# A change to a kernel

A Trainium2 kernel in raw Bass. Each change is traced through the code before it is run; then its result is given, and at the end why.

## The kernel

This version passes the check below. Parts that the changes do not touch are left out, as marked.

~~~python
import itertools
from contextlib import ExitStack
import concourse.bass as bass
from concourse import mybir
ALU = mybir.AluOpType
ACT = mybir.ActivationFunctionType
AX = mybir.AxisListType
F32 = mybir.dt.float32
BF16 = mybir.dt.bfloat16
I32 = mybir.dt.int32
U32 = mybir.dt.uint32
P = 128
PAIR = 16
# ... lines 14 to 19 stand in the diff
EPS = 1e-5
def gnn_kernel(nc, x, src, dst, etype, eweight, W_rel, b_rel, W_loop, W_gat, attn_l, attn_r, b_gat,
               W_fuse, b_fuse, W_gate, b_gate, out):
    N, D = x.shape
    E = src.shape[0]
    L, R = W_rel.shape[0], W_rel.shape[1]
    H, DH = attn_l.shape[1], attn_l.shape[2]
    assert D == P and H * DH == D
    T = -(-N // P)
    NP_ = T * P
    EP = 125
    EC = E // EP
    assert EP * EC == E
    ROW = 2 * D + H
    NULL = NP_ * R
# ... lines 35 to 41 stand in the diff
    ZW = D + H + H + D
    HB = 25
    assert EC % (3 * HB) == 0 and T % 2 == 1
    RC = R // 4
    assert RC * D == 512
    LO = 64
    HI = NP_ // LO
    CLS = P
# ... lines 50 to 55 stand in the diff
    assert ROUNDS % 2 == 1 and T % 2 == 1 and T > ROUNDS + 10
    assert HI == 2 * T and T <= HB
    with ExitStack() as ctx:
        def sb(name, shape, dt=F32):
            return ctx.enter_context(nc.sbuf_tensor(name, shape, dt))
        def ps(name, shape):
            return ctx.enter_context(nc.psum_tensor(name, shape, F32))
        def sem(name):
            return ctx.enter_context(nc.semaphore(name))
# ... lines 65 to 75 stand in the diff
        lower = sb("lower", [P, P])
        lo_to_node = [[sb(f"lo_to_node{c}{o}", [P, P]) for o in range(2)] for c in range(2)]
# ... lines 78 to 87 stand in the diff
        attn_tmp = sb("attn_tmp", [P, D])
        wfuse = sb("wfuse", [P, 2, D])
        wgate = sb("wgate", [P, D])
        brel = sb("brel", [P, L])
# ... lines 92 to 99 left out
        meta = sb("meta", [P, T + 1, META])
        hT = [sb(f"hT{i}", [P, P]) for i in range(2)]
        rows = [sb(f"rows{i}", [P, R, ROW]) for i in range(2)]
        degree = sb("degree", [P, T])
        before = sb("before", [P, T])
# ... lines 105 to 121 left out
        tile_slots_f = sb("tile_slots_f", [T, 1])
        tile_slots = sb("tile_slots", [1, T], I32)
        FLAT = 17 * ROW
        late = sb("late", [P, 2 * FLAT])
# ... lines 126 to 139 left out
                 for j in range(3)]
        oh_cls = scratch[:, 0:CLS * T // 2].bitcast(BF16).rearrange("p (v t) -> p v t", t=T)
# ... lines 142 to 149 stand in the diff
        sort_key = sb("sort_key", [EP, 1], U32)
        sort_val = sb("sort_val", [EP, 1], I32)
# ... lines 152 to 163 left out
        slots = {b: home.rearrange("p (k f) -> p k f", f=ROW) for b, home in homes.items()}
# ... lines 165 to 167 left out
        def weighted(b, lo, hi):
            return slots[b][:, lo:hi, D:ROW].rearrange("p k (h e) -> p k h e", e=EX)
        def logits_of(b, lo, hi):
            return slots[b][:, lo:hi, D + DH:ROW:EX]
        stage_head = sb("stage_head", [P, PAIR], U32)
# ... lines 173 to 178 stand in the diff
        blk_start_u = sb("blk_start_u", [P, 1], U32)
        blk_f = sb("blk_f", [P, 2, ELL])
        er_cur = sb("er_cur", [P, 1, H])
        raw = sb("raw", [P, 17, H])
        leaky = sb("leaky", [P, 17, H])
# ... lines 184 to 193 left out
        hgT = sb("hgT", [P, P])
# ... lines 195 to 201 stand in the diff
        nv = sb("newton", [P, 2])
        nv_i = sb("newton_i", [P, 1], I32)
# ... lines 204 to 206 left out
        ps_cnt = ps("ps_cnt", [P, 512])
# ... lines 208 to 233 left out
        s_saved = [sem(f"rows{i}_saved") for i in range(2)]
# ... lines 235 to 264 left out
        s_slots_f = sem("slots_by_tile_ready")
        s_slots_ps = sem("slots_by_tile_in_one_row")
        s_slots = sem("tile_slots_ready")
        s_ell = [sem(f"ell_of_tiles_{t0}_to_{t1 - 1}_gathered") for t0, t1 in ELL_CHUNKS]
        s_ell_ok = sem("ell_ready")
        s_stored = sem("rows_stored")
# ... lines 271 to 280 left out
        s_head = sem("first_pair_staged")
        s_mid = sem("middle_staged")
        s_tail = sem("tail_staged")
        s_staged = sem("hub_indices_staged")
        s_blk = sem("block_step")
        s_landed = {b: sem(f"slots_{b}_landed") for b in ("H", "M1", "T", "M2")}
# ... lines 287 to 289 left out
        s_raw = sem("raw_logits_ready")
        s_leaky = sem("leaky_ready")
# ... lines 292 to 308 left out
        s_norm = sem("norm_step")
# ... lines 310 to 315 stand in the diff
            return ap.rearrange("p (f o) -> p f o", o=1).to_broadcast([ap.shape[0], ap.shape[1], n])
        def counter(eng, name, value):
            reg = eng.alloc_register(name)
            eng.reg_mov(reg, value)
            return reg
        def load_slots(eng, t):
            n = eng.value_load(tile_slots[0:1, bass.ds(t, 1)], min_val=PAIR, max_val=E)
            pairs = eng.alloc_register(f"pairs_{nc.next_id()}")
            in_first = eng.alloc_register(f"in_first_{nc.next_id()}")
# ... lines 325 to 331 left out
        def hub_blocks(eng, pairs):
# ... lines 333 to 336 left out
            eng.reg_sub(blocks, pairs, 1)
            eng.reg_alu(blocks, blocks, (BLOCK // PAIR).bit_length() - 1, ALU.logical_shift_right)
            def groups_of_block():
                eng.reg_alu(now, left, BLOCK // PAIR, ALU.min)
# ... lines 341 to 346 stand in the diff
            sp.dma_start(dst_i[:], dst.rearrange("(p c) -> p c", p=EP)).then_inc(s_dload, 16)
            for l in range(L):
                sp.dma_start(wz[:, l, 0:D + H].rearrange("p (h e) -> p h e", e=EX)[:, :, 0:DH],
                             W_gat[l].rearrange("d (h c) -> d h c", h=H)).then_inc(s_wload, 16)
            sp.dma_start(wz[:, :, D + 2 * H:ZW], W_loop.rearrange("l d o -> d l o")).then_inc(s_wload, 16)
# ... lines 352 to 362 left out
            sp.dma_start(src_i[:], src.rearrange("(p c) -> p c", p=EP)).then_inc(s_eload, 16)
            sp.dma_start(typ_i[:], etype.rearrange("(p c) -> p c", p=EP)).then_inc(s_eload, 16)
            sp.dma_start(dst_next[0:EP - 1, :], dst[1:1 + (EP - 1) * EC].rearrange("(p c) -> p c", p=EP - 1)
                         ).then_inc(s_eload, 16)
            sp.dma_start(dst_next[EP - 1:EP, 0:EC - 1],
                         dst[(EP - 1) * EC + 1:E].rearrange("(p c) -> p c", p=1)).then_inc(s_eload, 16)
            sp.dma_start(dst_next[EP - 1:EP, EC - 1:EC],
                         dst[E - 1:E].rearrange("(p c) -> p c", p=1)).then_inc(s_eload, 16)
            sp.dma_start(ew[:], eweight.rearrange("(p c) -> p c", p=EP)).then_inc(s_ewload, 16)
            load_x(ROUNDS, T - 1, s_xload[1])
            sp.wait_ge(s_const, 2)
            sp.dma_start(meta_nat[0:N - (T - 1) * P, T - 1, M_X:M_ELL], x[(T - 1) * P:N, :]).then_inc(s_xload[2], 16)
            n_rows = counter(sp, "sp_rows", 2)
            def save_rows(t, k):
                to = table[0][bass.ds(t * (P * R), P * R), :].rearrange("(p r) f -> p (r f)", r=R)
                sp.wait_ge(s_rows, n_rows)
                sp.reg_add(n_rows, n_rows, 1)
                sp.dma_start(to, rows[k][:].rearrange("p r f -> p (r f)")).then_inc(s_saved[k], 16)
            with sp.Fori(0, T // 2) as i:
                save_rows(2 * i, 0)
                save_rows(2 * i + 1, 1)
            save_rows(T - 1, 0)
# ... lines 385 to 390 stand in the diff
            g.memset(meta_nat[:, T - 1, :], 0.0).then_inc(s_const, 1)
            g.memset(ones[:], 1.0).then_inc(s_const, 1)
            pool.wait_ge(s_const, 2)
            g.affine_select(out=ident[:], in_=ones[:], pattern=[[-1, P]], compare_op=ALU.is_equal, fill=0.0,
                            base=0, channel_multiplier=1).then_inc(s_const, 1)
            g.affine_select(out=upper[:], in_=ones[:], pattern=[[1, P]], compare_op=ALU.is_gt, fill=0.0,
                            base=0, channel_multiplier=-1).then_inc(s_const, 1)
            g.affine_select(out=lower[:], in_=ones[:], pattern=[[-1, P]], compare_op=ALU.is_gt, fill=0.0,
                            base=0, channel_multiplier=1).then_inc(s_const, 1)
            for c in range(2):
                for o in range(2):
                    g.affine_select(out=lo_to_node[c][o][:], in_=ones[:], pattern=[[-2, P]], compare_op=ALU.is_equal,
# ... lines 403 to 409 stand in the diff
            g.memset(null_row[:], 0.0).then_inc(s_const, 1)
            pool.wait_ge(s_const, CONSTS - 3)
            g.memset(null_row[:, D + DH:ROW:EX], NEG).then_inc(s_const, 1)
            g.iota(meta_nat[:, :, M_ID], [[P, T]], base=0, channel_multiplier=1,
                   allow_small_or_imprecise_dtypes=True).then_inc(s_const, 1)
            g.memset(meta_nat[:, 0:T - 1, 3], 0.0).then_inc(s_const, 1)
# ... lines 416 to 422 stand in the diff
                           ).then_inc(s_edge_saved, 16)
            pool.dma_start(wfuse[:], W_fuse.rearrange("(k d) o -> d k o", k=2)).then_inc(s_bload, 16)
            pool.dma_start(wgate[:], W_gate[0:D, :]).then_inc(s_bload, 16)
            for l in range(L):
# ... lines 427 to 438 left out
            with pool.If(bad > 0):
# ... lines 440 to 445 left out
                pool.dma_start(edge_rows_raw[:].rearrange("(p c) o -> p (c o)", p=EP),
                               edge_rows[0:E, :].rearrange("(p c) o -> p (c o)", p=EP)).then_inc(s_copy, 16)
# ... lines 448 to 450 left out
                with pool.Fori(0, EC) as c:
                    at = c * EP
                    pool.dma_start(sort_key[:], edge_cells[bass.ds(at, EP), :].bitcast(U32)).then_inc(s_sort_ld, 16)
                    pool.dma_start(sort_val[:], edge_rows_raw[bass.ds(at, EP), :]).then_inc(s_sort_ld, 16)
                    pool.dma_start(sort_keys[:], edge_cells[bass.ds(at, EP), :].bitcast(U32).rearrange("c o -> o c")
                                   .to_broadcast([EP, EP])).then_inc(s_sort_ld, 16)
# ... lines 457 to 509 left out
            at = counter(pool, "pool_at", 0)
# ... lines 511 to 531 left out
            def hub_indices(stage, K):
                pool.reg_add(at_now, at, 0)
                here = pool.snap(at_now, min_val=0, max_val=ELL - K)
                g.tensor_copy(stage.bitcast(I32), ell_hub[:, bass.ds(here, K)]).then_inc(s_staged, 1)
# ... lines 536 to 538 left out
            def next_block(t, first):
                def done():
                    pool.wait_ge(s_blk, n_blk)
                    pool.reg_add(n_blk, n_blk, 1)
                with pool.If(first):
                    g.tensor_copy(blk_start[:], meta[:, bass.ds(t, 1), M_START]).then_inc(s_blk, 1)
                    done()
                    g.tensor_copy(blk_left[:], meta[:, bass.ds(t, 1), M_CNT]).then_inc(s_blk, 1)
                    done()
                g.tensor_scalar(blk_start[:], blk_start[:], float(BLOCK), float(E), ALU.add, ALU.min
                                ).then_inc(s_blk, 1)
                done()
                g.tensor_scalar(blk_left[:], blk_left[:], -float(BLOCK), None, ALU.add).then_inc(s_blk, 1)
                done()
                g.tensor_copy(blk_start_u[:], blk_start[:]).then_inc(s_blk, 1)
                done()
                pool.indirect_dma_start(
                    out=ell_hub[:], out_offset=None, in_=edge_rows[:],
                    in_offset=bass.IndirectOffsetOnAxis(ap=blk_start_u[:], axis=0)).then_inc(s_blk_ld, 16)
                pool.wait_ge(s_blk_ld, 16)
                pool.wait_ge(s_acc, n_group)
                pool.wait_ge(s_stored, n_stored_pool)
                with pool.If(first):
                    pool.inc_swdge_sem([s_landed["M2"], s_blk_ld], [16 * PAIR, 16], mode="sub")
# ... lines 563 to 569 stand in the diff
                g.tensor_tensor(blk_f[:, 0], blk_f[:, 0], blk_f[:, 1], ALU.mult).then_inc(s_blk, 1)
                done()
                g.tensor_scalar(ell_hub[:], blk_f[:, 0], float(NULL), None, ALU.add).then_inc(s_blk, 1)
                done()
            def store_tile(l, nth=None):
# ... lines 575 to 582 left out
                pool.indirect_dma_start(
                    out=table[(l + 1) % 2][0:NP_ * R, :].rearrange("(n r) f -> n (r f)", r=R),
                    out_offset=bass.IndirectOffsetOnAxis(ap=stage_id[:], axis=0),
                    in_=rows[0][:].rearrange("p r f -> p (r f)"), in_offset=None).then_inc(s_stored, 16)
                pool.reg_add(n_stored_pool, n_stored_pool, 16)
            def store_result(t):
                pool.wait_ge(s_yo, t + 1)
                pool.indirect_dma_start(
                    out=out, out_offset=bass.IndirectOffsetOnAxis(ap=id_u[:, t:t + 1], axis=0),
                    in_=yo[:, t, :], in_offset=None, bounds_check=N - 1, oob_is_err=False).then_inc(s_out, 16)
            def tile(l, t):
                n, pairs, in_first = load_slots(pool, t)
                pool.wait_ge(s_head, n_tile)
                free("H")
                gather(l, "H", stage_head)
                if l < L - 1:
                    with pool.If(t > 1):
                        store_tile(l)
                with pool.If(in_first > 1):
                    pool.wait_ge(s_mid, n_tile)
                    free("M1")
                    gather(l, "M1", stage_mid[:, 0:PAIR])
                    with pool.If(in_first > 2):
                        free("M2")
                        gather(l, "M2", stage_mid[:, PAIR:2 * PAIR])
                        with pool.If(in_first > 3):
                            free("M1")
                            gather(l, "M1", stage_mid[:, 2 * PAIR:3 * PAIR])
                pool.wait_ge(s_tail, n_tile)
                pool.reg_add(n_tile, n_tile, 1)
                with pool.If(pairs > BLOCK // PAIR):
                    blocks, groups_of_block = hub_blocks(pool, pairs)
                    with pool.Fori(0, blocks) as b:
                        next_block(t, b < 1)
                        pool.reg_mov(at, 0)
                        with pool.Fori(0, groups_of_block()):
                            free("M2")
                            hub_indices(stage_hub[:], PAIR)
                            gather(l, "M2", stage_hub)
                    hub_indices(stage_tail[:], PAIR - 1)
                with pool.If(bits(pool, n, PAIR - 1) > 0):
                    free("T")
                    gather_tail(l, n, PAIR // 2)
# ... lines 626 to 640 left out
        def _(act):
# ... lines 642 to 676 left out
            for t in range(T):
# ... lines 678 to 680 left out
                s.activation(meta[:, t, M_ER:META], ps_er[t % 2], ACT.Copy).then_inc(s_er, 1)
            n_g = counter(act, "act_group", 1)
            n_e = counter(act, "act_epi", 1)
            def group():
                act.wait_ge(s_logit, n_g)
                s.activation(wgt[:, :, :, 0], logit[:], ACT.Exp).then_inc(s_wgt, 1)
                act.reg_add(n_g, n_g, 1)
# ... lines 688 to 703 left out
            def next_rows(l, t):
                if l < L - 1:
                    act.wait_ge(s_stored, n_stored)
# ... lines 707 to 711 left out
                    s.activation(meta[:, bass.ds(t, 1), M_ER:META],
                                 ps_z[:, D + H:ZW].rearrange("p (o f) -> p o f", o=1), ACT.Copy).then_inc(s_rows, 1)
# ... lines 714 to 720 stand in the diff
                groups = act.snap(n_groups, min_val=1, max_val=E // PAIR + 1)
                group()
                if not first:
# ... lines 724 to 736 stand in the diff
                        group()
                if first:
                    act.wait_ge(s_merge_logit, l + 1)
                    s.activation(wgt[:, 0:2, :, 0], logit[:, 0:2], ACT.Exp).then_inc(s_merge_wgt, 1)
            act.wait_ge(s_bload, 16 * (5 + 3 * L))
            act.wait_ge(s_slots, 1)
# ... lines 743 to 754 stand in the diff
                next_rows(l, T - 1)
        @block.tensor
        def _(pe):
# ... lines 758 to 763 left out
            def transpose_x(t, k):
                if t in X_PIECES[1:]:
                    pe.wait_ge(s_xload[X_PIECES.index(t) - 1], 16)
                pe.transpose(mix[k], meta_nat[:, t, M_X:M_ELL], ident[:]).then_inc(s_xT_ps, 1)
# ... lines 768 to 786 left out
            for j in range(3):
                pe.sem_inc(s_oh_used[j], 1)
# ... lines 789 to 837 left out
            pe.matmul(ps_cnt[:, 128:128 + T], ones[:], before[:], start=False, stop=True).then_inc(s_start_ps, 1)
# ... lines 839 to 847 left out
            for c in range(-(-T // 4)):
                tiles = range(4 * c, min(4 * c + 4, T))
                place = (ps_place, ps_cnt)[c % 2][:, 0:len(tiles) * CLS].rearrange("p (t v) -> p t v", v=CLS)
# ... lines 851 to 862 left out
            pe.transpose(ps_cnt[0:T, 0:P], most[:], ident[:]).then_inc(s_most_ps, 1)
            next_tile()
            pe.wait_ge(s_slots_f, 1)
            pe.transpose(ps_cnt[0:1, 128:128 + T], tile_slots_f[:], ident[0:T, 0:T]).then_inc(s_slots_ps, 1)
            for t in range(next(tile), T):
                natural_tile(t, t % 2, next_x=t < T - 1)
            def transpose_ranked(t, k):
                pe.transpose(mix[k], meta[:, t, M_X:M_ELL], ident[:]).then_inc(s_xT_ps, 1)
            pe.wait_ge(s_meta_first, 16)
# ... lines 872 to 877 stand in the diff
                pe.reg_add(n_hT[k], n_hT[k], 1)
# ... lines 879 to 884 left out
            pe.wait_ge(s_bload, 16 * (5 + 3 * L))
            pe.wait_ge(s_slots, 1)
            n_e = counter(pe, "pe_epi", 1)
            n_e0 = counter(pe, "pe_epi0", 1)
            def transpose_sums(l):
                pe.wait_ge(s_h2, n_h)
                pe.transpose(mix[0], hr[:], ident[:])
                pe.transpose(mix[1], hg[:].rearrange("p h c -> p (h c)"), ident[:]).then_inc(s_T_ps, 1)
# ... lines 893 to 920 left out
            def tile(l):
                transpose_sums(l)
                pe.reg_add(n_h, n_h, 1)
                fuse(l)
                gate(l)
                next_table(l)
# ... lines 927 to 930 left out
        def _(dve):
            v = nc.vector
            done = 0
            def step(ins):
                nonlocal done
                done += 1
                ins.then_inc(s_v, 1)
                dve.wait_ge(s_v, done)
# ... lines 939 to 950 left out
            def onehots(batch, j):
                dve.wait_ge(s_oh_used[j], n)
                at = batch * HB
# ... lines 954 to 990 left out
            v.scalar_tensor_tensor(src_i[:], src_i[:], float(R), typ_i[:], ALU.mult, ALU.add).then_inc(s_edge_rows, 1)
            step(v.tensor_tensor(dst_next[:], dst_i[:], dst_next[:], ALU.is_gt))
            v.tensor_reduce(unsorted_f[0:EP, :], dst_next[:], AX.X, ALU.add).then_inc(s_uns_in, 1)
            dve.wait_ge(s_ewload, 16)
            v.tensor_reduce(wsum[0:EP, 0:1], ew[:], AX.X, ALU.add).then_inc(s_tws, 1)
            count_rounds(ROUNDS // 2, ROUNDS)
            dve.wait_ge(s_hist, 1)
            v.tensor_copy(counts[:].rearrange("p v c -> p (v c)"), ps_cnt[:, 0:2 * HI]).then_inc(s_cnt, 1)
# ... lines 999 to 1008 left out
            v.tensor_scalar(unsorted_i[:], ps_cnt[0:1, 256:257], 1.0, None, ALU.min).then_inc(s_uns, 1)
            step(v.tensor_copy(starts[:], ps_cnt[:, 128:128 + T]))
            v.tensor_copy(start_u[:], starts[:]).then_inc(s_start, 1)
            step(v.tensor_scalar(tw_mean[:], ps_cnt[:, 260:261], 1.0 / E, None, ALU.mult))
            v.tensor_tensor(oh_cls, bc(cls[:], CLS), values[:, :, 0:T], ALU.is_equal).then_inc(s_cls, 1)
            step(v.tensor_scalar(half_i[:], degree[:], 1.0, None, ALU.add))
            step(v.tensor_scalar(half_i[:], half_i[:], 1, None, ALU.logical_shift_right))
# ... lines 1016 to 1022 stand in the diff
                                 ).then_inc(s_cls_cum, 1)
            dve.wait_ge(s_above_ps, 1)
            step(v.tensor_copy(cls_above[:], ps_place[:, 128:129]))
# ... lines 1026 to 1028 left out
            def diagonals(c):
                tiles = chunks[c]
                v.tensor_tensor(diag[c % 2][:, 0:len(tiles)], bc(ident[:], len(tiles)),
                                bc_last(cls_base[:, tiles[0]:tiles[-1] + 1], CLS), ALU.mult).then_inc(s_diag, 1)
            diagonals(0)
            diagonals(1)
            for c, tiles in enumerate(chunks):
                dve.wait_ge(s_place_ps, c + 1)
                place = (ps_place, ps_cnt)[c % 2][:, 0:len(tiles) * CLS].rearrange("p (t v) -> p t v", v=CLS)
# ... lines 1038 to 1051 left out
            dve.wait_ge(s_bload, 16 * (5 + 3 * L))
            step(v.tensor_scalar(gate_bias[:], bgate[:, 1:2], tw_mean[:], bgate[:, 0:1], ALU.mult, ALU.add))
            v.tensor_scalar(gate_bias[:], gate_bias[:], 0.5, None, ALU.mult).then_inc(s_gbias, 1)
# ... lines 1055 to 1093 left out
            step(v.tensor_copy(rank_tile[:], in_tile_u[:]))
            step(v.tensor_tensor(in_tile, bc(rank_tile[:], T), bc_last(iota_slot[:, 0:T], T), ALU.is_equal))
# ... lines 1096 to 1103 stand in the diff
            dve.wait_ge(s_slots_ps, 1)
# ... lines 1105 to 1111 stand in the diff
            v.tensor_tensor(blk_start_u[SPLIT:P, :], first[:, M_START:M_START + 1], first[:, M_HALF:M_HALF + 1], ALU.add
                            ).then_inc(s_half_start, 1)
            v.tensor_tensor(second[:, M_START:M_START + 1], first[:, M_START:M_START + 1],
                            first[:, M_HALF:M_HALF + 1], ALU.add)
# ... lines 1116 to 1136 stand in the diff
            n_lowered = counter(dve, "v_lowered", 1)
            n_norm = counter(dve, "v_norm", 1)
# ... lines 1139 to 1141 left out
            tail_lands = counter(dve, "v_tail_lands", 0)
            meta_flat = meta[:].rearrange("p t f -> p (t f)")
# ... lines 1144 to 1153 stand in the diff
                v.memset(logits_of("T", 1, slots_of_tail + 1), LEAST)
            def stage_this_tail(t, in_tail, in_first):
                with dve.If(in_tail > HALF):
# ... lines 1157 to 1176 stand in the diff
                dve.wait_ge(s_peak, n_g)
                v.tensor_tensor(logit[:, lo:K + 1], leaky[:, lo:K + 1], peak[:].to_broadcast([P, K + 1 - lo, H]),
# ... lines 1179 to 1185 stand in the diff
                v.tensor_reduce(acc[:, 0:D], messages(b, lo, K + 1).rearrange("p k d -> p d k"), AX.X, ALU.add
                                ).then_inc(s_part, 1)
                if meanwhile:
                    meanwhile()
                dve.wait_ge(s_keep, n_g)
                dve.wait_ge(s_wgt, n_g)
                v.tensor_tensor(weighted(b, lo, K + 1), weighted(b, lo, K + 1),
                                wgt[:, lo:K + 1].to_broadcast([P, K + 1 - lo, H, EX]), ALU.mult).then_inc(s_product, 1)
                dve.wait_ge(s_part, n_g)
                dve.wait_ge(s_product, n_g)
                v.tensor_reduce(acc[:, D:ROW], slots[b][:, lo:K + 1, D:ROW].rearrange("p k f -> p f k"), AX.X, ALU.add
                                ).then_inc(s_acc, 1)
                dve.reg_add(n_g, n_g, 1)
            n_c = counter(dve, "v_carried", 1)
            def start_tile(l, t):
                if l == 0:
                    dve.wait_ge(s_er, n_t)
                v.tensor_copy(er_cur[:], meta[:, bass.ds(t, 1), M_ER:M_LOOP]).then_inc(s_tile, 1)
# ... lines 1204 to 1237 left out
            def epilogue(l, t):
# ... lines 1239 to 1244 left out
                elif l == L - 1:
# ... lines 1246 to 1250 left out
                    v.tensor_scalar(yo[:, bass.ds(t, 1)].rearrange("p o f -> p (o f)"), y[:], mv[:, 0:1], nv[:, 0:1],
                                    ALU.subtract, ALU.mult).then_inc(s_yo, 1)
                else:
                    dve.wait_ge(s_T, n_T)
                if l < L - 1:
                    dve.reg_add(n_T, n_T, 1)
                    dve.wait_ge(s_stored, n_stored)
                    dve.reg_add(n_stored, n_stored, 16)
                    v.tensor_copy(stage_id[:].bitcast(I32), id_u[:, bass.ds(t, 1)].bitcast(I32)).then_inc(s_id, 1)
# ... lines 1260 to 1274 left out
            def tile(l, t, first=False):
                n, pairs, in_first = load_slots(dve, t)
# ... lines 1277 to 1283 stand in the diff
                with dve.If(in_first > 1):
                    group("M1")
                    with dve.If(in_first > 2):
                        group("M2")
                        with dve.If(in_first > 3):
                            group("M1")
                            with dve.If(pairs > BLOCK // PAIR):
                                blocks, groups_of_block = hub_blocks(dve, pairs)
                                dve.reg_mov(lower_by, 16 * PAIR)
                                with dve.Fori(0, blocks):
                                    dve.wait_ge(s_lowered, n_lowered)
                                    dve.reg_add(n_lowered, n_lowered, 1)
                                    dve.reg_sub(low, n_land["M2"], lower_by)
                                    dve.reg_alu(n_land["M2"], low, 16 * PAIR, ALU.max)
                                    dve.reg_mov(lower_by, 16 * BLOCK)
                                    with dve.Fori(0, groups_of_block()):
                                        group("M2")
                stage_next_mid(t)
                with dve.If(in_tail > 0):
                    dve.wait_ge(s_tail, n_t)
                    dve.reg_alu(tail_lands, n, PAIR - 1, ALU.bitwise_and)
                    dve.reg_alu(tail_lands, tail_lands, 16, ALU.mult)
                    dve.reg_add(n_land["T"], n_land["T"], tail_lands)
                    with dve.If(in_tail > HALF):
                        group("T", K=PAIR - 1)
                    with dve.Else():
                        group("T", K=HALF)
                if first:
                    merge_halves(l)
                end_tile(t)
# ... lines 1314 to 1341 left out
~~~

## The check

Each version is built for the chip and then run in the instruction-level simulator with its race detector on. The run must end, and the outputs must be finite and agree with the reference within bounds. A version can fail by a data race, a semaphore race, a deadlock, NaN or inf, wrong values, a read of memory that it has not written, or a refusal by the build. The simulator fills memory that was never written with NaN and refuses most reads of bytes that still belong to an earlier tile.

## Change 1, to the kernel above

~~~diff
--- before.py
+++ after.py
@@ -14,6 +14,7 @@
 HALF = 8
 BLOCK = 64
 ELL = BLOCK + PAIR
+LIST = ELL + 2
 NEG = -1.0e30
 LEAST = -1.0e37
 SLOPE = 0.2
@@ -35,7 +36,8 @@
     EX = DH + 1
     M_START, M_CNT, M_ID, M_HALF, M_X = 0, 1, 2, 3, 4
     M_ELL = M_X + D
-    SCATTERED = M_ELL + ELL
+    M_LIST = M_ELL + 1
+    SCATTERED = M_ELL + LIST
     M_ER = SCATTERED
     M_LOOP = M_ER + H
     META = M_LOOP + D
@@ -50,6 +52,10 @@
     SPLIT = P // 2
     assert N + SPLIT <= NP_
     CONSTS = 17
+    BY_SP = 80
+    BY_ACT = P - BY_SP
+    LOADED = 16
+    assert BY_SP % LOADED == 0 and BY_ACT % LOADED == 0
     ROUNDS = EC // (3 * HB)
     HISTORY = 5
     X_PIECES = (0, 2, ROUNDS, T - 1)
@@ -65,11 +71,12 @@
         def dram(name, shape, dt=F32):
             return nc.dram_tensor(name, shape, dt).ap()
         table = [dram(f"table{i}", [NP_ * R + 1, ROW]) for i in range(2)]
-        edge_rows = dram("edge_rows", [E + ELL, 1], I32)
+        edge_rows = dram("edge_rows", [E + LIST, 1], I32)
         edge_rows_raw = dram("edge_rows_raw", [E, 1], I32)
         edge_cells = dram("edge_cells", [E, 1], I32)
         cursors = dram("cursors", [NP_, 1])
         meta_ranked = dram("meta_ranked", [NP_, SCATTERED])
+        lone_rows = dram("lone_rows", [T, P], I32)
         ident = sb("ident", [P, P])
         ones = sb("ones", [P, P])
         upper = sb("upper", [P, P])
@@ -78,10 +85,10 @@
         upper_bf = sb("upper_bf", [P, P], BF16)
         lo_pairs = sb("lo_pairs", [P, LO, 2], BF16)
         iota_row = sb("iota_row", [P, P], BF16)
-        iota_slot = sb("iota_slot", [P, ELL])
+        iota_slot = sb("iota_slot", [P, LIST])
         null_row = sb("null_row", [P, ROW])
         zeros_bf = sb("zeros_bf", [P, P], BF16)
-        tail_idx = sb("tail_idx", [P, ELL], I32)
+        tail_idx = sb("tail_idx", [P, LIST], I32)
         wrel = sb("wrel", [P, L, R * D])
         wz = sb("wz", [P, L, ZW])
         attn = sb("attn", [P, 2, L, D])
@@ -142,8 +149,8 @@
         diag, picked = ([scratch[:, CLS * T // 2 + (2 * i + j) * 512:][:, 0:512].rearrange("p (t v) -> p t v", t=4)
                          for j in range(2)] for i in range(2))
         assert CLS * T // 2 + 4 * 512 <= 3 * W
-        ell_valid = late[:, 6 * EC:6 * EC + T * ELL // 2].bitcast(BF16).rearrange("p (t j) -> p t j", t=T)
-        assert T * ELL // 2 <= 2 * EC
+        ell_valid = late[:, 6 * EC:6 * EC + T * LIST // 2].bitcast(BF16).rearrange("p (t j) -> p t j", t=T)
+        assert T * LIST % 2 == 0 and T * LIST // 2 <= 2 * EC
         in_tile = scratch[:, 0:T * T].rearrange("p (v t) -> p v t", t=T)
         ELL_CHUNKS = ((0, 9), (9, 17), (17, T))
         ell_int = meta_nat[:, :, M_ELL:SCATTERED].bitcast(I32)
@@ -173,6 +180,11 @@
         stage_mid = sb("stage_mid", [P, BLOCK - PAIR], U32)
         stage_tail = sb("stage_tail", [P, PAIR - 1], U32)
         stage_hub = sb("stage_hub", [P, PAIR], U32)
+        lone = sb("lone", [P, T])
+        lone_at = sb("lone_at", [T, P], I32)
+        lone_sp = sb("lone_sp", [1, 2 * BY_SP], I32)
+        lone_act = sb("lone_act", [1, 2 * BY_ACT], I32)
+        lone_row = sb("lone_row", [P, 2 * ROW])
         stage_id = sb("stage_id", [P, 1], U32)
         blk_start = sb("blk_start", [P, 1])
         blk_left = sb("blk_left", [P, 1])
@@ -195,7 +207,8 @@
         hc = sb("hc", [P, P])
         th = sb("th", [P, P])
         y = sb("y", [P, D])
-        yo = sb("yo", [P, T, D])
+        yo = wrel[:].rearrange("p l f -> p (l f)")[:, 0:T * D].rearrange("p (t d) -> p t d", d=D)
+        assert T * D <= (L - 1) * R * D
         stats = sb("stats", [P, 6])
         mv = sb("mv", [P, 2])
         ve = sb("ve", [P, 1])
@@ -310,6 +323,15 @@
         s_gated = sem("gating_step")
         s_yo = sem("normed_ready")
         s_out = sem("output_saved")
+        s_lone = sem("lone_edges_picked")
+        s_lone_ps = sem("lone_edges_transposed")
+        s_lone_at = sem("places_of_lone_rows_ready")
+        s_lone_saved = sem("places_of_lone_rows_saved")
+        s_at_sp = sem("places_loaded_for_sync")
+        s_at_act = sem("places_loaded_for_scalar")
+        s_lone_sp = sem("lone_rows_fetched_by_sync")
+        s_lone_act = sem("lone_rows_fetched_by_scalar")
+        s_taken = sem("lone_rows_taken")
         def bc(ap, n):
             return ap.rearrange("p (o f) -> p o f", o=1).to_broadcast([ap.shape[0], n, ap.shape[1]])
         def bc_last(ap, n):
@@ -341,6 +363,13 @@
                 eng.reg_sub(left, left, now)
                 return eng.snap(now, min_val=1, max_val=BLOCK // PAIR)
             return eng.snap(blocks, min_val=1, max_val=E // BLOCK), groups_of_block
+        table_flat = [table[i].rearrange("(o n) f -> o (n f)", o=1) for i in range(2)]
+        def fetch_lone(eng, l, parity, places, at, lanes, landed, regs):
+            eng.reg_load(regs, places[0:1, at:at + len(regs)])
+            for reg, p in zip(regs, lanes):
+                place = eng.snap(reg, min_val=0, max_val=NULL * ROW)
+                eng.dma_start(lone_row[p:p + 1, bass.ds(parity, ROW)], table_flat[l % 2][:, bass.ds(place, ROW)]
+                              ).then_inc(landed, 16)
         block = ctx.enter_context(nc.Block())
         @block.sync
         def _(sp):
@@ -385,6 +414,32 @@
             by_rank = meta_ranked[:].rearrange("(t p) f -> p t f", p=P)
             sp.wait_ge(s_scatter, 16 * T)
             sp.dma_start(meta[:, 2:T, 0:SCATTERED], by_rank[:, 2:T, :]).then_inc(s_meta, 16)
+            sp.wait_ge(s_lone_at, 1)
+            sp.dma_start(lone_rows, lone_at[:]).then_inc(s_lone_saved, 16)
+            sp.wait_ge(s_lone_saved, 16)
+            regs = [sp.alloc_register(f"sp_place{i}") for i in range(LOADED)]
+            n_at = counter(sp, "sp_at", 16)
+            n_taken = counter(sp, "sp_taken", 1)
+            lone_all = lone_rows.rearrange("(o t) p -> o (t p)", o=1)
+            def lone_tile(l, t, k):
+                sp.dma_start(lone_sp[:, k * BY_SP:(k + 1) * BY_SP], lone_all[:, bass.ds(t * P, BY_SP)]
+                             ).then_inc(s_at_sp, 16)
+                sp.wait_ge(s_at_sp, n_at)
+                sp.reg_add(n_at, n_at, 16)
+                sp.wait_ge(s_taken, n_taken)
+                sp.reg_add(n_taken, n_taken, 1)
+                for c in range(0, BY_SP, LOADED):
+                    fetch_lone(sp, l, k * ROW, lone_sp, k * BY_SP + c, range(c, c + LOADED), s_lone_sp, regs)
+            for k in range(2):
+                sp.wait_ge(s_saved[k], 16 * (T // 2 + 2 - k))
+            sp.wait_ge(s_stored, 16)
+            sp.wait_ge(s_out, 16)
+            for l in range(L):
+                if l:
+                    sp.wait_ge(s_stored, 16 * (1 + l * T))
+                with sp.Fori(0, T // 2) as i:
+                    lone_tile(l, 2 * i + 1, 1)
+                    lone_tile(l, 2 * i + 2, 0)
         @block.gpsimd
         def _(pool):
             g = nc.gpsimd
@@ -403,7 +458,7 @@
                                     fill=0.0, base=2 * LO * o - c, channel_multiplier=1).then_inc(s_const, 1)
             g.iota(iota_row[:], [[1, P]], base=0, channel_multiplier=0,
                    allow_small_or_imprecise_dtypes=True).then_inc(s_const, 1)
-            g.iota(iota_slot[:], [[1, ELL]], base=0, channel_multiplier=0,
+            g.iota(iota_slot[:], [[1, LIST]], base=0, channel_multiplier=0,
                    allow_small_or_imprecise_dtypes=True).then_inc(s_const, 1)
             g.memset(zeros_bf[:], 0.0).then_inc(s_const, 1)
             g.memset(tail_idx[:], 0).then_inc(s_const, 1)
@@ -416,7 +471,7 @@
             pool.wait_ge(s_const, CONSTS)
             pool.dma_start(table[0][NULL:NULL + 1, :], null_row[0:1, :]).then_inc(s_stored, 16)
             pool.dma_start(table[1][NULL:NULL + 1, :], null_row[0:1, :]).then_inc(s_out, 16)
-            pool.dma_start(edge_rows[E:E + ELL, :].rearrange("(o c) k -> o (c k)", o=1), tail_idx[0:1, :]
+            pool.dma_start(edge_rows[E:E + LIST, :].rearrange("(o c) k -> o (c k)", o=1), tail_idx[0:1, :]
                            ).then_inc(s_edge_saved, 16)
             pool.wait_ge(s_edge_rows, 1)
             pool.dma_start(edge_rows[0:E, :].rearrange("(p c) o -> p (c o)", p=EP), src_i[:]
@@ -563,7 +618,7 @@
                 with pool.Else():
                     pool.inc_swdge_sem([s_landed["M2"], s_blk_ld], [16 * BLOCK, 16], mode="sub")
                 pool.sem_inc(s_lowered, 1)
-                g.tensor_scalar(blk_f[:, 0], iota_slot[:], blk_left[:], None, ALU.is_lt).then_inc(s_blk, 1)
+                g.tensor_scalar(blk_f[:, 0], iota_slot[:, 0:ELL], blk_left[:], None, ALU.is_lt).then_inc(s_blk, 1)
                 done()
                 g.tensor_scalar(blk_f[:, 1], ell_hub[:], -float(NULL), None, ALU.add).then_inc(s_blk, 1)
                 done()
@@ -714,7 +769,27 @@
                     act.reg_add(n_tab, n_tab, 1)
             n_stored = counter(act, "act_stored", 16)
             n_groups = counter(act, "act_groups", 0)
-            def tile(l, t, first=False):
+            places = [act.alloc_register(f"act_place{i}") for i in range(LOADED)]
+            n_at = counter(act, "act_at", 16)
+            n_taken = counter(act, "act_taken", 1)
+            n_parity = counter(act, "act_parity", 0)
+            lone_all = lone_rows.rearrange("(o t) p -> o (t p)", o=1)
+            def lone_places(t):
+                act.dma_start(lone_act[:, 0:BY_ACT], lone_all[:, bass.ds((t + 1) * P + BY_SP, BY_ACT)]
+                              ).then_inc(s_at_act, 16)
+            def lone_chunk(l, c):
+                if c == 0:
+                    act.wait_ge(s_at_act, n_at)
+                    act.reg_add(n_at, n_at, 16)
+                    act.wait_ge(s_taken, n_taken)
+                    act.reg_add(n_taken, n_taken, 1)
+                    act.reg_sub(n_parity, ROW, n_parity)
+                here = act.snap(n_parity, min_val=0, max_val=ROW)
+                fetch_lone(act, l, here, lone_act, c * LOADED,
+                           range(BY_SP + c * LOADED, BY_SP + (c + 1) * LOADED), s_lone_act, places)
+            def tile(l, t, first=False, lone=True):
+                if lone:
+                    lone_places(t)
                 n = act.value_load(tile_slots[0:1, bass.ds(t, 1)], min_val=PAIR, max_val=E)
                 act.reg_add(n_groups, n, PAIR - 1)
                 act.reg_alu(n_groups, n_groups, PAIR.bit_length() - 1, ALU.logical_shift_right)
@@ -724,13 +799,24 @@
                     transposed(l)
                     fused(l)
                     gate(l)
+                if lone:
+                    if first and l:
+                        act.wait_ge(s_stored, 16 * (1 + l * T))
+                    lone_chunk(l, 0)
                 with act.If(groups > 1):
                     group()
+                    if lone:
+                        lone_chunk(l, 1)
                     with act.If(groups > 2):
                         group()
+                with act.Else():
+                    if lone:
+                        lone_chunk(l, 1)
                 if not first:
                     next_rows(l, act.snap(n_last, min_val=0, max_val=T - 1))
                     act.reg_add(n_last, n_last, 1)
+                if lone:
+                    lone_chunk(l, 2)
                 with act.If(groups > 3):
                     act.reg_sub(n_groups, n_groups, 3)
                     with act.Fori(0, act.snap(n_groups, min_val=1, max_val=E // PAIR)):
@@ -743,12 +829,17 @@
             act.wait_ge(s_gbias, 1)
             for k in range(2):
                 act.wait_ge(s_saved[k], 16 * (T // 2 + 2 - k))
+            act.wait_ge(s_lone_saved, 16)
+            act.wait_ge(s_stored, 16)
+            act.wait_ge(s_out, 16)
             n_last = counter(act, "act_last_tile", 0)
             for l in range(L):
                 act.reg_mov(n_last, 0)
+                act.reg_mov(n_parity, 0)
                 tile(l, 0, first=True)
-                with act.Fori(1, T) as t:
+                with act.Fori(1, T - 1) as t:
                     tile(l, t)
+                tile(l, T - 1, lone=False)
                 transposed(l)
                 fused(l)
                 gate(l)
@@ -872,6 +963,8 @@
             pe.wait_ge(s_rows, T + 1)
             transpose_ranked(0, 1)
             pe.wait_ge(s_meta, 16)
+            pe.wait_ge(s_lone, 1)
+            pe.transpose(ps_cnt[0:T, 256:256 + P], lone[:], ident[:]).then_inc(s_lone_ps, 1)
             for t in range(T):
                 k = (t + 1) % 2
                 pe.wait_ge(s_hT[k], n_hT[k])
@@ -1016,7 +1109,7 @@
             v.tensor_copy(meta_nat[:, :, M_HALF], half_i[:])
             v.tensor_copy(meta_nat[:, :, M_CNT], degree[:])
             v.tensor_copy(meta_nat[:, :, M_START], starts[:])
-            step(v.tensor_tensor(ell_valid, bc(iota_slot[:], T), bc_last(degree[:], ELL), ALU.is_lt))
+            step(v.tensor_tensor(ell_valid, bc(iota_slot[:], T), bc_last(degree[:], LIST), ALU.is_lt))
             dve.wait_ge(s_cls_ps, 1)
             step(v.tensor_copy(cls_count[:], ps_place[:, 64:64 + T]))
             v.tensor_tensor_scan(cls_cum[:], ones[:, 0:T], cls_count[:], 0.0, ALU.mult, ALU.add
@@ -1096,8 +1189,7 @@
             step(v.tensor_tensor(in_tile, in_tile, bc(degree[:], T), ALU.mult))
             v.tensor_reduce(most[:], in_tile, AX.X, ALU.max).then_inc(s_most, 1)
             dve.wait_ge(s_most_ps, 1)
-            step(v.tensor_reduce(tile_slots_f[:], ps_cnt[0:T, 0:P], AX.X, ALU.max))
-            v.tensor_scalar(tile_slots_f[:], tile_slots_f[:], float(PAIR), None, ALU.max).then_inc(s_slots_f, 1)
+            v.tensor_reduce(tile_slots_f[:], ps_cnt[0:T, 0:P], AX.X, ALU.max).then_inc(s_slots_f, 1)
             v.memset(acc[:], 0.0).then_inc(s_acc, 1)
             v.memset(logit[:], 0.0)
             v.memset(slots["T"], 0.0).then_inc(s_fill, 1)
@@ -1105,7 +1197,9 @@
             step(v.tensor_copy(tile_slots[:], ps_cnt[0:1, 128:128 + T]))
             step(v.tensor_scalar(tile_slots[:, 0:1], tile_slots[:, 0:1], 1.0, None, ALU.add))
             step(v.tensor_scalar(tile_slots[:, 0:1], tile_slots[:, 0:1], 1, None, ALU.logical_shift_right))
-            v.tensor_scalar(tile_slots[:, 0:1], tile_slots[:, 0:1], float(PAIR), None, ALU.max).then_inc(s_slots, 1)
+            step(v.tensor_scalar(tile_slots[:, 0:1], tile_slots[:, 0:1], float(PAIR), None, ALU.max))
+            v.tensor_scalar(tile_slots[:, 1:T], tile_slots[:, 1:T], -1.0, float(PAIR), ALU.add, ALU.max
+                            ).then_inc(s_slots, 1)
             dve.wait_ge(s_meta_first, 16)
             first, second = meta[0:SPLIT, 0], meta[SPLIT:P, 0]
             v.tensor_copy(blk_start_u[0:SPLIT, :], first[:, M_START:M_START + 1])
@@ -1116,21 +1210,31 @@
             step(v.tensor_tensor(second[:, M_CNT:M_CNT + 1], first[:, M_CNT:M_CNT + 1], first[:, M_HALF:M_HALF + 1],
                                  ALU.subtract))
             step(v.tensor_copy(first[:, M_CNT:M_CNT + 1], first[:, M_HALF:M_HALF + 1]))
-            step(v.tensor_scalar(blk_f[:, 0], iota_slot[:], meta[:, 0, M_CNT:M_CNT + 1], None, ALU.is_lt))
+            step(v.tensor_scalar(blk_f[:, 0], iota_slot[:, 0:ELL], meta[:, 0, M_CNT:M_CNT + 1], None, ALU.is_lt))
             dve.wait_ge(s_half_lists, 16)
             step(v.scalar_tensor_tensor(blk_f[:, 1], ell_hub[:], -float(NULL), blk_f[:, 0], ALU.add, ALU.mult))
-            step(v.tensor_scalar(meta[:, 0, M_ELL:M_ELL + ELL], blk_f[:, 1], float(NULL), None, ALU.add))
-            v.tensor_copy(stage_head[:], meta[:, 0, M_ELL:M_ELL + PAIR]).then_inc(s_head, 1)
-            v.tensor_copy(stage_mid[:], meta[:, 0, M_ELL + PAIR:M_ELL + BLOCK]).then_inc(s_mid, 1)
+            step(v.tensor_scalar(meta[:, 0, M_LIST:M_LIST + ELL], blk_f[:, 1], float(NULL), None, ALU.add))
+            v.tensor_copy(stage_head[:], meta[:, 0, M_LIST:M_LIST + PAIR]).then_inc(s_head, 1)
+            v.tensor_copy(stage_mid[:], meta[:, 0, M_LIST + PAIR:M_LIST + BLOCK]).then_inc(s_mid, 1)
             v.tensor_copy(meta[:, T, M_ELL:SCATTERED], meta[:, 0, M_ELL:SCATTERED]).then_inc(s_wrap, 1)
             dve.wait_ge(s_wrap, 1)
             dve.wait_ge(s_meta, 16)
+            v.tensor_copy(lone[:], meta[:, 0:T, M_ELL]).then_inc(s_lone, 1)
+            v.tensor_scalar(meta[:, 1:T, M_START], meta[:, 1:T, M_START], 1.0, None, ALU.add)
+            step(v.tensor_scalar(meta[:, 1:T, M_CNT], meta[:, 1:T, M_CNT], -1.0, None, ALU.add))
             v.tensor_copy(id_u[:], meta[:, 0:T, M_ID]).then_inc(s_ids, 1)
+            dve.wait_ge(s_lone_ps, 1)
+            v.tensor_scalar(lone_at[:], ps_cnt[0:T, 256:256 + P], float(ROW), None, ALU.mult).then_inc(s_lone_at, 1)
             dve.wait_ge(s_ids, 1)
             dve.wait_ge(s_fill, 1)
             dve.wait_ge(s_acc, 1)
             dve.wait_ge(s_slots, 1)
             dve.sem_inc(s_h2, 1)
+            dve.sem_inc(s_taken, 2)
+            n_lone = counter(dve, "v_lone", 0)
+            n_lone_sp = counter(dve, "v_lone_sp", 16 * BY_SP)
+            n_lone_act = counter(dve, "v_lone_act", 16 * BY_ACT)
+            n_took = counter(dve, "v_took", 3)
             n_land = {b: counter(dve, f"v_land_{b}", 16 * K if b != "T" else 0) for b, K in GROUPS.items()}
             n_g = counter(dve, "v_group", 1)
             n_t = counter(dve, "v_tile", 1)
@@ -1144,10 +1248,10 @@
             n_stored = counter(dve, "v_stored", 16)
             def stage_next_head(t):
                 dve.wait_ge(s_head, n_t)
-                v.tensor_copy(stage_head[:], meta_flat[:, bass.ds((t + 1) * META + M_ELL, PAIR)]).then_inc(s_head, 1)
+                v.tensor_copy(stage_head[:], meta_flat[:, bass.ds((t + 1) * META + M_LIST, PAIR)]).then_inc(s_head, 1)
             def stage_next_mid(t):
                 dve.wait_ge(s_mid, n_t)
-                v.tensor_copy(stage_mid[:], meta_flat[:, bass.ds((t + 1) * META + M_ELL + PAIR, BLOCK - PAIR)]
+                v.tensor_copy(stage_mid[:], meta_flat[:, bass.ds((t + 1) * META + M_LIST + PAIR, BLOCK - PAIR)]
                               ).then_inc(s_mid, 1)
             def clear_tail(slots_of_tail):
                 v.memset(messages("T", 1, slots_of_tail + 1), 0.0)
@@ -1157,20 +1261,32 @@
                     clear_tail(PAIR - 1)
                 with dve.Else():
                     clear_tail(HALF)
-                at = dve.snap(in_first * PAIR + (t * META + M_ELL), min_val=0, max_val=(T + 1) * META - PAIR)
+                at = dve.snap(in_first * PAIR + (t * META + M_LIST), min_val=0, max_val=(T + 1) * META - PAIR)
                 v.tensor_copy(stage_tail[:], meta_flat[:, bass.ds(at, PAIR - 1)]).then_inc(s_tail, 1)
-            def group(b, first=False, meanwhile=None, K=PAIR):
+            def take_lone(t):
+                dve.wait_ge(s_lone_sp, n_lone_sp)
+                dve.wait_ge(s_lone_act, n_lone_act)
+                dve.reg_add(n_lone_sp, n_lone_sp, 16 * BY_SP)
+                dve.reg_add(n_lone_act, n_lone_act, 16 * BY_ACT)
+                dve.reg_alu(n_lone, t, 1, ALU.bitwise_and)
+                dve.reg_mul(n_lone, n_lone, ROW)
+                here = dve.snap(n_lone, min_val=0, max_val=ROW)
+                v.tensor_copy(slots["H"][:, 0], lone_row[:, bass.ds(here, ROW)]).then_inc(s_taken, 1)
+                dve.wait_ge(s_taken, n_took)
+                dve.reg_add(n_took, n_took, 1)
+            def group(b, first=False, lone=False, meanwhile=None, K=PAIR):
                 lo = 1 if first else 0
+                new = 0 if lone else 1
                 dve.wait_ge(s_landed[b], n_land[b])
                 if b != "T":
                     dve.reg_add(n_land[b], n_land[b], 16 * K)
                 dve.wait_ge(s_acc, n_g)
-                v.tensor_tensor(raw[:, 1:K + 1], logits_of(b, 1, K + 1), er_cur[:].to_broadcast([P, K, H]), ALU.add
-                                ).then_inc(s_raw, 1)
+                v.tensor_tensor(raw[:, new:K + 1], logits_of(b, new, K + 1),
+                                er_cur[:].to_broadcast([P, K + 1 - new, H]), ALU.add).then_inc(s_raw, 1)
                 dve.wait_ge(s_raw, n_g)
-                v.scalar_tensor_tensor(leaky[:, 1:K + 1], raw[:, 1:K + 1], SLOPE, raw[:, 1:K + 1], ALU.mult, ALU.max
-                                       ).then_inc(s_leaky, 1)
-                v.memset(logits_of(b, 1, K + 1), 1.0)
+                v.scalar_tensor_tensor(leaky[:, new:K + 1], raw[:, new:K + 1], SLOPE, raw[:, new:K + 1],
+                                       ALU.mult, ALU.max).then_inc(s_leaky, 1)
+                v.memset(logits_of(b, new, K + 1), 1.0)
                 dve.wait_ge(s_leaky, n_g)
                 v.tensor_reduce(peak[:, 0], leaky[:, lo:K + 1].rearrange("p k h -> p h k"), AX.X, ALU.max
                                 ).then_inc(s_peak, 1)
@@ -1179,7 +1295,7 @@
                                 ALU.subtract).then_inc(s_logit, 1)
                 dve.wait_ge(s_logit, n_g)
                 v.tensor_copy(leaky[:, 0:1], peak[:]).then_inc(s_keep, 1)
-                if not first:
+                if not (first or lone):
                     v.tensor_copy(slots[b][:, 0], acc[:]).then_inc(s_carried, 1)
                     dve.wait_ge(s_carried, n_c)
                     dve.reg_add(n_c, n_c, 1)
@@ -1277,7 +1393,9 @@
                 in_tail = bits(dve, n, PAIR - 1)
                 stage_this_tail(t, in_tail, in_first)
                 start_tile(l, t)
-                group("H", first=True, meanwhile=lambda: stage_next_head(t))
+                if not first:
+                    take_lone(t)
+                group("H", first=first, lone=not first, meanwhile=lambda: stage_next_head(t))
                 if not first:
                     epilogue(l, dve.snap(n_last, min_val=0, max_val=T - 1))
                     dve.reg_add(n_last, n_last, 1)
~~~

### Trace

1. Hunks in order. `LIST = 82`; the meta row gains one lone column, with `M_LIST = M_ELL + 1`. Lanes are split `BY_SP = 80`, `BY_ACT = 48`, `LOADED = 16`. `edge_rows`, `iota_slot`, `tail_idx` and `ell_valid` widen; DRAM `lone_rows` is new. SBUF `lone`, `lone_at`, `lone_sp`, `lone_act` and `lone_row` are new; `yo` now aliases `wrel`. Nine semaphores are new. `fetch_lone` issues one-row DMAs. SP gains a loop over tiles, ACT gains `lone_places` and `lone_chunk`, PE gains a transpose into `ps_cnt[0:T, 256:384]`. DVE shifts starts and counts for tiles 1 to T-1, gains `take_lone`, and `group` gains `lone`.

2. Sizes. `RC * D == 512` with D = 128 gives RC = 4 and R = 16. `T <= HB` and odd gives T at most 25, so NULL is at most 3200*16 = 51200. ROW is 256 + H. Is `lone_at = place * ROW` exact in fp32? For H = 4 the maximum is 51200*260 = 13,312,000, below 2^24. For H = 8 it is 13,516,800, still below. The conversion to I32 is exact, and `max_val=NULL * ROW` with length ROW ends at the table's last row.

3. `ell_valid`: T*82/2 is 1025 at T = 25, and an assert covers the space. `meta[:, 0, M_LIST:M_LIST + ELL]` ends at M_ELL + 81, inside SCATTERED = M_ELL + 82. The furthest tail read starts at M_LIST + 64 and takes 15 columns, which also fits.

4. Does `yo` over `wrel` destroy weights still wanted? Its extent is asserted to be at most (L-1)*R*D, so layer L-1's weights are outside it. `yo` is written only under `elif l == L - 1`. By then the table of the last layer, the last that needs `wrel`, has been built, and the earlier slices were used up before that. This closes on the layer order. The L implied is at least 3, since T > 16.

5. Preparation of places. DVE copies `lone`, increments `s_lone`; PE waits 1, transposes to `ps_cnt` and increments `s_lone_ps`; DVE waits 1, writes `lone_at`; SP waits `s_lone_at` and stores, then waits `s_lone_saved` 16. ACT waits the same semaphore before reading `lone_rows`. DVE's previous read of `ps_cnt`, for `tile_slots`, precedes `s_slots` and `s_lone` on DVE, so the PE write does not meet it. The transpose output has T partitions and 128 columns inside a 512-column bank. Legal and ordered.

6. Counts. For t >= 1, start is raised by 1, count lowered by 1, and `tile_slots[:, 1:T]` by 1 with minimum 16. Tile 0 keeps its halved list, and `M_LIST` is filled for it. A node of degree zero has a lone place of NULL, whose row carries NEG. These agree.

7. In `group("H", lone=True)`, `lo = 0` and `new = 0`, so raw, leaky, logit, weights and both sums cover slots 0 to 16. Slot 0 is written by `take_lone`, and the wait `s_taken >= n_took` follows. `n_took` starts at 3 because `dve.sem_inc(s_taken, 2)` preloads 2; the first take makes it 3. That matches.

8. Buffer parity. SP writes tile 1 at ROW (k = 1), tile 2 at 0. DVE reads `(t & 1) * ROW`. ACT sets `n_parity` to 0 per layer and flips before use, so tile 1 goes to ROW. T-1 is even, so layers join without two equal parities in succession. Reuse: SP's third tile waits `s_taken >= 3`, which the first take supplies. No overwrite of an unread half.

9. ACT's semaphore `s_lone_act`. Can fetches for tile t+1 be in flight while DVE waits for tile t's 768? In tile t ACT calls `group()` before `lone_chunk(l, 0)`, and `group()` waits `s_logit`, which DVE gives only after `take_lone(t)`. Hence tile t+1's fetches start after tile t's were all seen. For tile 1 the fetches are issued in tile 0, and tile 2's only after tile 1's logits. One batch at a time; this one holds.

10. SP's semaphore `s_lone_sp`, same question. First trip: `lone_tile(l, 1, 1)` loads places, waits `s_at_sp >= 16`, then `s_taken >= 1`, met by the preload of 2. It issues 80 row DMAs, each `.then_inc(landed, 16)` on `s_lone_sp`, 1280 in all. Then `lone_tile(l, 2, 0)` loads places, waits `s_at_sp >= 32`, then `s_taken >= 2`, also met by the preload. It issues 80 more on the same `s_lone_sp`. Nothing between the batches waits on `s_lone_sp`: `s_at_sp` counts only the places load.

11. DVE's first take is `dve.wait_ge(s_lone_sp, n_lone_sp)` with 1280. Up to 2560 can be coming from 160 DMAs in flight. Does issue order on SP rescue it? The Trainium skill's DMA page says completion is not FIFO per issuing engine. It also says that two in-flight DMAs sharing one semaphore let a later one's early completions fill the earlier one's count. Where the split k is below 16, the sequencer writes the other 16 - k of 16 at once for each DMA. The second batch can thus add to the count before its data moves. The count 1280 is then reached by different sets of increments.

12. Does it persist in a middle trip? After take 1 `s_taken` is 3, so SP may issue tile 3 before DVE has waited for tile 2's DMAs; DVE then waits 2560 with tile 3's increments added. The last trip of a layer has no successor until `s_stored` passes, so only that one is safe. The two halves of `lone_row` are separate, but the semaphore is one. By contrast `s_landed` holds one semaphore per slot buffer.

13. Consequence. DVE's `tensor_copy(slots["H"][:, 0], lone_row[...])` reads partitions 0 to 79, which tile 1's DMAs write. The read is guarded only by that ambiguous count, so the defect is first one of the semaphore; stale or NaN rows are its data form.

14. Remaining places. Deadlock: `lone_chunk` waits only for takes two tiles back, and the `s_stored` wait at tile 0 of layer l follows a `group()` that already needed the full table. `lone_sp` halves are reloaded after in-order register loads on SP. Total count on `s_lone_sp` over L layers is 1280*24*L at T = 25; the Trainium skill does not say what a semaphore can hold, so nothing rests on it.

15. Weighing. Arithmetic, parity, aliasing and ACT's side close. The SP batches sharing `s_lone_sp`, with two tiles allowed in flight by the preload of 2, leave a wait that different increments can meet, from the first pair of tiles. The forecast is that the race detector reports a semaphore race at DVE's wait on `s_lone_sp`; a data race on `lone_row` is the less likely form of the same fault.

Verdict before the run: it fails with a semaphore race (chance of passing: 17 in 100).

### Result

The version failed with a semaphore race.

~~~text
SemaphoreRace: DVE (I-12065) waits for semaphore $223 lone_rows_fetched_by_sync >= 1280, which can be met by SP (I-138) (incremented it to 16), SP (I-143) (incremented it to 32), SP (I-148) (incremented it to 48), SP (I-153) (incremented it to 64), SP (I-158) (incremented it to 80), SP (I-163) (incremented it to 96), SP (I-168) (incremented it to 112), SP (I-173) (incremented it to 128), SP (I-178) (incremented it to 144), SP (I-183) (incremented it to 160), SP (I-188) (incremented it to 176), SP (I-193) (incremented it to 192), SP (I-198) (incremented it to 208), SP (I-203) (incremented it to 224), SP (I-208) (incremented it to 240), SP (I-213) (incremented it to 256), SP (I-219) (incremented it to 272), SP (I-224) (incremented it to 288), SP (I-229) (incremented it to 304), SP (I-234) (incremented it to 320), SP (I-239) (incremented it to 336), SP (I-244) (incremented it to 352), SP (I
~~~

## Trying a fix

Steps 10 to 12 found it: 1280 is `16 * BY_SP` in DVE's first wait on `s_lone_sp`, and the SP increments listed, up to 352 before the message is cut, can mix two batches. One semaphore per half of `lone_row` separates them; ACT's batches are already ordered.

~~~diff
--- before.py
+++ after.py
@@ -330,5 +330,5 @@
         s_at_sp = sem("places_loaded_for_sync")
         s_at_act = sem("places_loaded_for_scalar")
-        s_lone_sp = sem("lone_rows_fetched_by_sync")
+        s_lone_sp = [sem(f"lone_rows_fetched_by_sync_{k}") for k in range(2)]
         s_lone_act = sem("lone_rows_fetched_by_scalar")
         s_taken = sem("lone_rows_taken")
@@ -430,5 +430,5 @@
                 sp.reg_add(n_taken, n_taken, 1)
                 for c in range(0, BY_SP, LOADED):
-                    fetch_lone(sp, l, k * ROW, lone_sp, k * BY_SP + c, range(c, c + LOADED), s_lone_sp, regs)
+                    fetch_lone(sp, l, k * ROW, lone_sp, k * BY_SP + c, range(c, c + LOADED), s_lone_sp[k], regs)
             for k in range(2):
                 sp.wait_ge(s_saved[k], 16 * (T // 2 + 2 - k))
@@ -1265,11 +1265,14 @@
                 v.tensor_copy(stage_tail[:], meta_flat[:, bass.ds(at, PAIR - 1)]).then_inc(s_tail, 1)
             def take_lone(t):
-                dve.wait_ge(s_lone_sp, n_lone_sp)
                 dve.wait_ge(s_lone_act, n_lone_act)
-                dve.reg_add(n_lone_sp, n_lone_sp, 16 * BY_SP)
                 dve.reg_add(n_lone_act, n_lone_act, 16 * BY_ACT)
                 dve.reg_alu(n_lone, t, 1, ALU.bitwise_and)
                 dve.reg_mul(n_lone, n_lone, ROW)
                 here = dve.snap(n_lone, min_val=0, max_val=ROW)
+                with dve.If(here > 0):
+                    dve.wait_ge(s_lone_sp[1], n_lone_sp)
+                with dve.Else():
+                    dve.wait_ge(s_lone_sp[0], n_lone_sp)
+                    dve.reg_add(n_lone_sp, n_lone_sp, 16 * BY_SP)
                 v.tensor_copy(slots["H"][:, 0], lone_row[:, bass.ds(here, ROW)]).then_inc(s_taken, 1)
                 dve.wait_ge(s_taken, n_took)
~~~

The next batch on either semaphore needs the `s_taken` increment of the take that waited on it, so its increments come after that wait. Odd and even tiles share one count, raised after each even tile; T - 1 is even, so layers join correctly. Risks are the branch on `here`, one more semaphore, and a later fault that the early stop hid, perhaps a semaphore's range. The ordering argument outweighs these. Chance of passing: 69 in 100.

The patched version passed the check.

The run confirms that no wait the check reaches still has an ambiguous count; the patched version was not run on a chip. The 22 increments printed run from 16 to 352, below the 1280 of one batch; that a second batch can mix in follows from steps 10 to 12, not from the printed part of the message. The patch cures the fault: each half of `lone_row` has its own count, and two-tile prefetch stays. It costs one more semaphore and a branch in `take_lone`. That the branch meets odd and even tiles in turn rests on DVE's tile loop, which is left out. No hunk was tested alone.

## Why change 1 failed

The deciding rule comes from the Trainium skill's DMA page: when two in-flight DMAs share a semaphore, a later one's early completions can fill an earlier one's count, so each in-flight slot needs its own. That page reports stale data on trn2 in such a case.

Before the change there were no lone rows to fetch. The gathered slots were counted by `s_landed`, one semaphore per buffer, and Pool called `free` on a buffer before it gathered there again.

The trace in hindsight. The forecast was right, and by the true cause. Steps 10 and 11 decided it, and the patched version bears them out: with the preload of 2 kept and only the count separated, the check passes. Step 9's contrast also stands: ACT's semaphore was left as it was.

Step 2 is false in giving R as 16: `RC = R // 4` also allows 17 to 19. For an H of at most 8 its conclusion survives: 25 * 128 * 19 * 264 = 16,051,200, below 16,777,216.

Step 4 rests partly on left-out `wrel` reads, and its "at least 3" rests on the same R of 16: with R = 19 and T = 19 the assert allows L = 2. Step 12 is too wide in calling the last trip safe: a trip holds two tiles, and only the wait for its second, tile T-1, has no later batch in flight. Step 14 is false in saying that `lone_chunk` waits only for takes: its chunk 0 also waits on `s_at_act`, for a load that the same tile issued, so no deadlock follows from it. What step 14 says of `group()` and the full table rests on left-out waits.

To carry over. When a change prefetches into two buffers with DMAs counted on one semaphore, check whether the credit lets a second batch be issued before a wait, the consumer's or the issuer's own, has seen the whole first batch land; separate buffer halves do not separate the count.
